# Move the row-maxima transpose to the transposed-scores PSUM bank and its evacuation from VectorE to ScalarE

A Trainium2 kernel in raw Bass, reviewed for correctness before it was run.

## The reference

~~~python
import numpy as np
import jax
import jax.numpy as jnp
def _softmax(x, axis=-1):
    return jax.nn.softmax(x, axis=axis)
def _gelu(x):
    return jax.nn.gelu(x, approximate=True)
def _silu(x):
    return jax.nn.silu(x)
def _sigmoid(x):
    return jax.nn.sigmoid(x)
def _layernorm(x, axis=-1, eps=1e-05):
    m = jnp.mean(x, axis=axis, keepdims=True)
    v = jnp.var(x, axis=axis, keepdims=True)
    return (x - m) / jnp.sqrt(v + eps)
def _scatter_add(tgt, idx, src, axis=0):
    return tgt.at[idx].add(src)
def _segment_sum(src, seg, n):
    return jax.ops.segment_sum(src, seg, n)
kernel_name = 'mk_seq_preln_d1_jaxref_r4_5c7816'
def setup_inputs(seed: int=0):
    np.random.seed(seed)
    _w = jnp.asarray
    def _L0_attn_setup():
        import jax, jax.numpy as jnp
        import numpy as np
        B, S, H = (2, 512, 512)
        NH, HD = (16, H // 16)
        WINDOW = 256
        THETA = 10000.0
        EPS = 1e-06
        def rmsnorm(x, w):
            var = jnp.mean(jnp.square(x), axis=-1, keepdims=True)
            return x * jax.lax.rsqrt(var + EPS) * w
        def rope(x, cos, sin):
            d2 = x.shape[-1] // 2
            x1, x2 = (x[..., :d2], x[..., d2:])
            c = cos[None, :, None, :]
            s = sin[None, :, None, :]
            return jnp.concatenate([x1 * c - x2 * s, x2 * c + x1 * s], axis=-1)
        key = jax.random.key(seed)
        k1, k2, k3 = jax.random.split(key, 3)
        sc = 1.0 / np.sqrt(H)
        return {'hidden_states': jax.random.normal(k1, (B, S, H), dtype=jnp.float32), 'Wqkv': jax.random.normal(k2, (H, 3 * H), dtype=jnp.float32) * sc, 'q_norm_w': jnp.ones((H,), dtype=jnp.float32), 'k_norm_w': jnp.ones((H,), dtype=jnp.float32), 'Wo': jax.random.normal(k3, (H, H), dtype=jnp.float32) * sc}
    _L0_attn_in = _L0_attn_setup()
    def _L0_ffn_setup():
        import jax, jax.numpy as jnp
        import numpy as np
        def ternary_quantize(t, threshold, scale):
            return jnp.where(t > threshold, scale, jnp.where(t < -threshold, -scale, 0.0)).astype(t.dtype)
        key = jax.random.key(seed)
        k1, k2, k3 = jax.random.split(key, 3)
        B, S, D = (4, 1024, 512)
        x = jax.random.normal(k1, (B, S, D), dtype=jnp.float32)
        weight = jax.random.normal(k2, (D, D), dtype=jnp.float32) * 0.02
        rram_variation = jax.random.normal(k3, (D, D), dtype=jnp.float32) * 0.05
        return {'x': x, 'weight': weight, 'rram_variation': rram_variation}
    _L0_ffn_in = _L0_ffn_setup()
    _d = {'L0_attn_hidden_states': _L0_attn_in['hidden_states'], 'L0_attn_Wqkv': _L0_attn_in['Wqkv'], 'L0_attn_q_norm_w': _L0_attn_in['q_norm_w'], 'L0_attn_k_norm_w': _L0_attn_in['k_norm_w'], 'L0_attn_Wo': _L0_attn_in['Wo'], 'L0_ffn_weight': _L0_ffn_in['weight'], 'L0_ffn_rram_variation': _L0_ffn_in['rram_variation']}
    _x0 = _d['L0_attn_hidden_states']
    _d['L0_attn_hidden_states'] = jax.random.normal(jax.random.fold_in(jax.random.key(seed), 1), (1, 2048, 512), dtype=_x0.dtype)
    del _x0
    return _d
def reference(L0_attn_hidden_states, L0_attn_Wqkv, L0_attn_q_norm_w, L0_attn_k_norm_w, L0_attn_Wo, L0_ffn_weight, L0_ffn_rram_variation):
    def _L0_attn_ref(hidden_states, Wqkv, q_norm_w, k_norm_w, Wo):
        import jax, jax.numpy as jnp
        import numpy as np
        B, S, H = (2, 512, 512)
        NH, HD = (16, H // 16)
        WINDOW = 256
        THETA = 10000.0
        EPS = 1e-06
        def rmsnorm(x, w):
            var = jnp.mean(jnp.square(x), axis=-1, keepdims=True)
            return x * jax.lax.rsqrt(var + EPS) * w
        def rope(x, cos, sin):
            d2 = x.shape[-1] // 2
            x1, x2 = (x[..., :d2], x[..., d2:])
            c = cos[None, :, None, :]
            s = sin[None, :, None, :]
            return jnp.concatenate([x1 * c - x2 * s, x2 * c + x1 * s], axis=-1)
        b, s, h = hidden_states.shape
        qkv = hidden_states @ Wqkv
        q, k, v = jnp.split(qkv, 3, axis=-1)
        q = rmsnorm(q, q_norm_w)
        k = rmsnorm(k, k_norm_w)
        q = q.reshape(b, s, NH, HD)
        k = k.reshape(b, s, NH, HD)
        v = v.reshape(b, s, NH, HD)
        inv_freq = 1.0 / THETA ** (jnp.arange(0, HD, 2, dtype=jnp.float32) / HD)
        freqs = jnp.arange(s, dtype=jnp.float32)[:, None] * inv_freq[None, :]
        cos, sin = (jnp.cos(freqs), jnp.sin(freqs))
        q = rope(q, cos, sin)
        k = rope(k, cos, sin)
        q_idx = jnp.arange(s)[:, None]
        k_idx = jnp.arange(s)[None, :]
        mask = (q_idx >= k_idx) & (q_idx - k_idx <= WINDOW - 1)
        scale = 1.0 / np.sqrt(HD)
        scores = jnp.einsum('bqhd,bkhd->bhqk', q, k) * scale
        scores = jnp.where(mask[None, None, :, :], scores, jnp.float32(-jnp.inf))
        probs = jax.nn.softmax(scores, axis=-1)
        o = jnp.einsum('bhqk,bkhd->bqhd', probs, v).reshape(b, s, h)
        return o @ Wo
    def _L0_ffn_ref(x, weight, rram_variation):
        import jax, jax.numpy as jnp
        import numpy as np
        def ternary_quantize(t, threshold, scale):
            return jnp.where(t > threshold, scale, jnp.where(t < -threshold, -scale, 0.0)).astype(t.dtype)
        TH_X, SC_X = (0.33, 0.5)
        TH_W, SC_W = (0.2, 0.6)
        x_q = ternary_quantize(x, TH_X, SC_X)
        w_q = ternary_quantize(weight, TH_W, SC_W)
        w_rram = w_q + rram_variation
        return jnp.einsum('bsd,od->bso', x_q, w_rram)
    x = L0_attn_hidden_states
    x = x + _L0_attn_ref(_layernorm(x, axis=-1), L0_attn_Wqkv, L0_attn_q_norm_w, L0_attn_k_norm_w, L0_attn_Wo)
    x = x + _L0_ffn_ref(_layernorm(x, axis=-1), L0_ffn_weight, L0_ffn_rram_variation)
    return x
_drawn_inputs = setup_inputs
def setup_inputs(seed=0):
    import zlib
    import numpy as np
    out = dict(_drawn_inputs(seed))
    spreads = {'L0_attn_q_norm_w': (1.0, 0.2), 'L0_attn_k_norm_w': (1.0, 0.2)}
    factors = {}
    for name, (base, spread) in spreads.items():
        noise = np.random.default_rng([zlib.crc32(name.encode()), seed]).standard_normal(out[name].shape)
        drawn = base * np.exp(spread * noise) if base else spread * noise
        out[name] = jnp.asarray(drawn.astype(out[name].dtype))
    for name, factor in factors.items():
        out[name] = (out[name] * factor).astype(out[name].dtype)
    return out
~~~

## The kernel before

This version passed the check below.

Parts that the change does not touch are left out, as marked.

~~~python
from contextlib import ExitStack
import numpy as np
import concourse.bass as bass
from concourse import mybir
F32 = mybir.dt.float32
F32R = mybir.dt.float32r
BF16 = mybir.dt.bfloat16
U32 = mybir.dt.uint32
ALU = mybir.AluOpType
ACT = mybir.ActivationFunctionType
AX_X = mybir.AxisListType.X
P = 128
SEQ, DIM = 2048, 512
HEADS, HEAD_DIM = 16, 32
HALF = HEAD_DIM // 2
WINDOW = 256
TILES = SEQ // P
CHUNKS = DIM // P
GROUP = 512
GT = GROUP // P
GROUPS = SEQ // GROUP
PAIRS = TILES // 2
STEPS = HEADS * PAIRS
STACKED = 3 * HEAD_DIM
NSTACK = 3
ST_LAG = 10
PV_LAG = 11
NPT = 5
LN_EPS, RMS_EPS, THETA = 1e-5, 1e-6, 10000.0
SCALE = 1.0 / float(np.sqrt(HEAD_DIM))
TH_X, SC_X, TH_W, SC_W = 0.33, 0.5, 0.2, 0.6
LOWEST = -3.0e38
def build(nc, x_d, wqkv_d, qkw_d, wo_d, wf_d, rram_d, cos_d, sin_d, ident_d, out_d):
    ctx = ExitStack()
    with ctx:
        def sb(name, shape, dt=F32):
            return ctx.enter_context(nc.sbuf_tensor(name, shape, dt))
        def steps(name):
            return ctx.enter_context(nc.semaphore(name))
        sum_scr = nc.dram_tensor("sum_scr", [2, HEADS, SEQ // 2], F32, kind="Internal").ap()
        rec_scr = nc.dram_tensor("rec_scr", [2, HEADS, SEQ // 2], F32, kind="Internal").ap()
        qk_scr = nc.dram_tensor("qk_scr", [2, HEADS, 3, HEAD_DIM, SEQ], F32, kind="Internal").ap()
        ones_scr = nc.dram_tensor("ones_scr", [1, SEQ], F32, kind="Internal").ap()
# ... lines 44 to 102 left out
        psum = ctx.enter_context(nc.psum_tensor("psum", [P, 8, 512], F32))
        BANK_XT, BANK_SUMS, BANK_PAIR, BANK_RMS = 0, 1, 2, 6
        BANK_ST, BANK_O = 4, 6
        BANK_WO, BANK_XQ, BANK_FFN = 0, 7, 5
        NWO = 5
# ... lines 108 to 150 left out
        def pair_free(engine, n):
# ... lines 152 to 157 left out
            else:
                engine.wait_ge(v_out, 4 * g + 2 * (p - 4) + 2)
        def qk_raw(p):
            if p < 2:
# ... lines 162 to 188 left out
        LOW_DVE = [8 * GROUPS - i for i in (8, 7, 4, 3)]
        M_TR = {4 * c + 5: c for c in range(2 * HEADS)}
        TERN = [36, 52, 68, 84]
        TERN_OPS = {t + 2 * i: (k, i) for k, t in enumerate(TERN) for i in range(4)}
        W_TR = {TERN[i // 2] + 8 + 6 * (i % 2): i for i in range(8)}
        STAGED = {4 * c + 5 + PV_LAG + 3 * (c == 0): c for c in range(2 * HEADS)}
        after = {2 * c + half: 32 * c + 29 + PV_LAG + 6 * half for c in range(CHUNKS) for half in range(2)}
        LOAD_SUMS = {n + 3 - u % 2: u for u, n in after.items()}
        RECIP = {n + 5 - u % 2: u for u, n in after.items()}
        STORE_RECS = {n + 6 - u % 2: u for u, n in after.items()}
        SPREAD = {n + 8 - u % 2: u for u, n in after.items()}
        DIVIDE = {n + 11 - u % 2 + 2 * q: 2 * u + q for u, n in after.items() for q in range(2)}
        EARLY_O = [STEPS - 3, STEPS + 1, STEPS + 5]
        SPLIT_O = [(0, 0), (0, 1), (0, 2), (1, 0), (1, 1), (1, 2), (0, 3), (1, 3)] + [
            (g, c) for g in (2, 3) for c in range(CHUNKS)]
        BY_DVE = (0, CHUNKS - 1)
        LATE_STORES = {6: 2, 12: 3, 18: 6, 22: 7}
        LAST = STEPS + 32
        WO_S = [16, 20, 24, 28]
        block = ctx.enter_context(nc.Block())
        @block.sync
        def _(eng):
# ... lines 211 to 221 left out
            def store_half(g, c):
                n = 8 * g + c
                qk, hg, half = c // 4, (c // 2) % 2, c % 2
                for s in range(3):
# ... lines 226 to 231 left out
                    stored = a_half if n < 8 * GROUPS - 4 else a_last
                    eng.dma_start(dst, f32(high_buffer(n) if high else low_buffer(n))).then_inc(stored[n % 4], 16)
            load_x(0)
            eng.dma_start(ident[:, :], ident_d).then_inc(a_const, 16)
# ... lines 236 to 242 left out
            eng.wait_ge(const_set, 4)
            eng.dma_start(ones_scr.rearrange("r (b t) -> (r b) t", t=P), ones[0:TILES, :]).then_inc(a_one, 16)
            eng.wait_ge(xhat, GT)
            load_x(1)
# ... lines 247 to 264 left out
            def prepare_stack(i):
# ... lines 266 to 268 left out
                else:
                    eng.wait_ge(v_mm, TILES)
                eng.dma_start(f32(k_stack[i][STACKED:STACKED + 1, :]), ones_scr).then_inc(a_ones[i], 16)
            def load_stack(h, half):
                i = h % NSTACK
                cols = slice(half_from(h), SEQ) if half else slice(0, half_from(h))
                if h >= NSTACK:
                    eng.wait_ge(st, TILES * (h - NSTACK) + TILES // 2 * (half + 1))
                for qk, stack in ((0, q_stack), (1, k_stack)):
                    eng.dma_start(f32(stack[i][0:STACKED, cols]),
# ... lines 279 to 295 left out
            for s in range(LAST):
                if s in M_TR:
                    c = M_TR[s]
                    h, half = divmod(c, 2)
                    eng.wait_ge(m_row, c + 1)
                    dst = q_stack[h % NSTACK][STACKED:STACKED + 1, 1024 * half:1024 * (half + 1)]
                    eng.dma_start(f32(dst), f32(max_rows[:, c % 2, :])).then_inc(a_rows[c % 2], 16)
                if s == 6:
                    load_stack(1, 1)
# ... lines 305 to 310 left out
                if s == 30:
                    for i in range(2, 4):
                        eng.wait_ge(a_half[i], 48 * (2 * GROUPS - 1))
                        eng.wait_ge(a_last[i], 48)
                if s % PAIRS == 6 and NSTACK <= s // PAIRS + 2 < HEADS:
                    load_stack(s // PAIRS + 2, 0)
                if s % PAIRS == 2 and NSTACK <= s // PAIRS + 1 < HEADS:
                    load_stack(s // PAIRS + 1, 1)
                if s in STAGED:
                    c = STAGED[s]
# ... lines 321 to 356 left out
                if s in (STEPS + PV_LAG + 2, STEPS + PV_LAG + 4):
                    eng.wait_ge(expd, 2 * STEPS)
                    eng.wait_ge(selected, 2 * STEPS - HEADS)
                    eng.wait_ge(pv, STEPS // 2)
                    for t in ((0, 1) if s == STEPS + PV_LAG + 2 else (2, 3)):
                        load_x3(t)
                if s + 6 in WO_S[2:]:
                    load_wo(WO_S.index(s + 6))
                if s + 8 in TERN:
# ... lines 366 to 371 left out
                    eng.dma_start(stage_w[:, k % 2, DIM:2 * DIM], rram_d[P * k:P * (k + 1), :]).then_inc(a_wraw2[k % 2], 16)
            for t in range(TILES):
                if t + 4 < TILES:
                    load_x3(t + 4)
                if t >= 3:
                    eng.wait_ge(out_s, t - 2)
                    eng.dma_start(out_tiles[t - 3], out_stage[:, (t - 3) % 4, :]).then_inc(a_out[(t - 3) % 4], 16)
            for t in range(TILES - 3, TILES):
                eng.wait_ge(out_s, t + 1)
                eng.dma_start(out_tiles[t], out_stage[:, t % 4, :]).then_inc(a_out[t % 4], 16)
            for i in range(4):
                eng.wait_ge(a_out[i], 16 * (TILES // 4))
        @block.tensor
        def _(eng):
            SPLIT = ((0, 0), (0, 1), (1, 0))
            def transpose_x(t):
# ... lines 388 to 391 left out
                for k in range(CHUNKS):
                    last = nc.tensor.transpose(psum[:, xt_bank(t), P * k:P * (k + 1)],
                                               x_hat[:, t % 2, P * k:P * (k + 1)], ident[:, :])
                last.then_inc(xtr, 1)
            def project_qk(g, p):
                n = 6 * g + p
                pair_free(eng, n)
                for half in range(2):
# ... lines 400 to 402 left out
                    for k in range(CHUNKS):
                        for a, b in SPLIT:
                            w = wqk[:, a, k, 256 * p + P * half:256 * p + P * (half + 1)]
                            last = nc.tensor.matmul(psum[:, BANK_PAIR + 2 * (n % 2) + half, :], w,
                                                    x_t[g % 2][:, b, k, :], start=(k == 0 and a + b == 0),
                                                    stop=(k == CHUNKS - 1 and a == 1))
                    last.then_inc(qk_mm, 1)
            def project_v(g, p, e):
# ... lines 411 to 416 left out
                for k in range(CHUNKS):
                    for a, b in SPLIT:
                        last = nc.tensor.matmul(psum[:, BANK_PAIR + 2 * (n % 2) + e, :],
                                                x_t[g % 2][:, b, k, P * i:P * (i + 1)],
                                                wv[:, a, k, :], start=(j == 0), stop=(j == 11))
                        j += 1
                last.then_inc(v_mm, 1)
            def sum_squares(g, s):
# ... lines 425 to 427 left out
                for i in range(GT):
                    last = nc.tensor.matmul(psum[:, BANK_SUMS, i:i + 1], sqsum[:, s, P * i:P * (i + 1)],
                                            ones[:, 0:1], start=True, stop=True)
                last.then_inc(sq_mm, 1)
            def spread_rms(g, s):
                eng.wait_ge(diag_s, GT * (2 * g + s) + GT)
                if g:
                    eng.wait_ge(scaled, 8 * (g - 1) + 4 * s + 4)
                nc.tensor.matmul(psum[:, BANK_RMS + s, :], ones[:, :], diag[:, s, :],
                                             start=True, stop=True).then_inc(rms_mm, 1)
            eng.wait_ge(a_const, 16)
# ... lines 439 to 441 left out
            for g in range(GROUPS):
# ... lines 443 to 454 left out
                for e in range(2):
                    project_v(g, 1, e)
                    if e == (1 if g + 1 < GROUPS else 0):
                        spread_rms(g, 1)
            def scores(n):
# ... lines 460 to 463 left out
                if j in (0, half_from(h) // (2 * P)):
                    half = int(j > 0)
                    eng.wait_ge(a_stack[h % NSTACK][half], 32 * (h // NSTACK + 1))
                if n >= 2:
                    eng.wait_ge(maxed, n - 1)
                elif n == 0:
                    eng.wait_ge(r_dev, 2 * GROUPS)
                    eng.wait_ge(xt_low, TILES)
                else:
                    eng.wait_ge(v_out, TILES - 2)
                qs, ks = q_stack[h % NSTACK], k_stack[h % NSTACK]
                for e in range(2):
                    qt = 2 * j + e
                    k0 = max(0, qt - 2)
                    last = nc.tensor.matmul(psum[:, 2 * (n % 2) + e, P * (k0 - qt + 2):3 * P],
                                            qs[0:STACKED, P * qt:P * (qt + 1)],
                                            ks[0:STACKED, P * k0:P * (qt + 1)], start=True, stop=True)
                last.then_inc(score, 1)
            def maxima_to_rows(c, s):
                h, half = divmod(c, 2)
                eng.wait_ge(maxed, 4 * c + 4)
                nc.tensor.transpose(psum[0:PAIRS, 2 * (s % 2), 3 * P:4 * P],
                                    f32(neg_max[:, h % 2, PAIRS * half:PAIRS * (half + 1)]), ident[:, :]).then_inc(m_tr, 1)
            def transpose_w(i):
                k, d0 = divmod(i, 2)
                eng.wait_ge(w_tern, 4 * k + 4)
                return k, 2 * d0
            def scores_t(n):
                h, j = head_pair(n)
                c = 2 * h + min(2 * j + 3, TILES - 1) // PAIRS
                eng.wait_ge(a_rows[c % 2], 16 * (c // 2 + 1))
                if n == 0:
                    eng.wait_ge(v_out, TILES)
                qs, ks = q_stack[h % NSTACK], k_stack[h % NSTACK]
                for e in range(2):
                    kt = 2 * j + e
                    if 2 * (n - 1) + e >= 0:
                        eng.wait_ge(expd, 2 * (n - 1) + e + 1)
                    q1 = min(TILES, kt + 3)
                    last = nc.tensor.matmul(psum[:, BANK_ST + e, 0:P * (q1 - kt)],
                                            ks[0:STACKED + 1, P * kt:P * (kt + 1)],
                                            qs[0:STACKED + 1, P * kt:P * q1], start=True, stop=True)
                    last.then_inc(st, 1)
            def products_of(jj):
                if jj == 0:
                    return [(0, 0, 1, True, True), (0, 1, 1, True, False), (1, 1, 1, False, True)]
                return [(2 * jj - 1, 2 * jj, 2, True, False), (2 * jj - 2, 2 * jj, 1, False, False),
                        (2 * jj + 1, 2 * jj + 1, 1, False, False), (2 * jj, 2 * jj, 2, False, True)]
            def times_v(n, part):
                h, j = head_pair(n)
                c = n // 4
                eng.wait_ge(selected, (2 * PAIRS - 1) * h + min(2 * (j - 1 + part) + 1, 2 * PAIRS - 2) + 1)
                if n % 4 == 1 and part == 0:
                    if c - 2 >= 0:
                        eng.wait_ge(staged, c - 1)
                    if n == 1:
                        eng.wait_ge(scaled, 8 * GROUPS)
                first = 2 * P * (n // 2 % 2)
                lanes = [products_of(j - 1), products_of(j)]
                for i in (2 * part, 2 * part + 1):
                    for lane in range(2):
                        if i >= len(lanes[lane]):
                            continue
                        kt, q0, width, start, stop = lanes[lane][i]
                        probs = prob[:, (n - j + kt // 2) % NPT, kt % 2, P * (q0 - kt):P * (q0 - kt + width)]
                        at = first + P * (q0 - 2 * (j - 1 + lane))
                        for r, w in ((2 * lane, v[:, kt, HEAD_DIM * h:HEAD_DIM * (h + 1)]),
                                     (2 * lane + 1, ones[:, 0:HEAD_DIM])):
                            last = nc.tensor.matmul(psum[32 * r:32 * r + 32, BANK_O + c % 2, at:at + P * width], w,
                                                    probs, start=start, stop=stop, tile_position=(0, 32 * r))
                if part:
                    last.then_inc(pv, 1)
            for s in range(STEPS + PV_LAG + 1):
                n = s - PV_LAG
                if n % 2 and 0 <= s - ST_LAG < STEPS:
                    scores_t(s - ST_LAG)
                if s < STEPS:
                    scores(s)
                else:
                    if s - 2 < STEPS:
                        eng.wait_ge(maxed, s - 1)
                if s in M_TR:
                    maxima_to_rows(M_TR[s], s)
                if s in W_TR:
                    k, d0 = transpose_w(W_TR[s])
                    for e in range(2):
                        last = nc.tensor.transpose(psum[:, 2 * (s % 2) + e, 3 * P:4 * P],
                                                   w_fold[:, k % 2, P * (d0 + e):P * (d0 + e + 1)], ident[:, :])
                    last.then_inc(w_tr, 1)
                if n % 2 == 0 and 0 <= s - ST_LAG < STEPS:
                    scores_t(s - ST_LAG)
                if n > 0 and n % 2 == 0:
                    for part in range(2):
                        times_v(n - 1, part)
            def project_o(t, chunks):
                g, i = divmod(t, GT)
                if chunks[0] == 0:
                    if t >= NWO:
                        eng.wait_ge(x1_s, t - NWO + 1)
                    elif t == 0:
                        eng.wait_ge(wo_high, CHUNKS)
                        eng.wait_ge(wo_low, CHUNKS)
                        eng.wait_ge(maxed, STEPS)
                        eng.wait_ge(expd, 2 * STEPS)
                for c in chunks:
                    n = SPLIT_O.index((g, c))
                    eng.wait_ge(o_high, n + 1)
                    if (g, c) == BY_DVE:
                        eng.wait_ge(o_low_dve, 1)
                    else:
                        eng.wait_ge(o_low, n - (n > SPLIT_O.index(BY_DVE)) + 1)
                    for a, b in SPLIT:
                        last = nc.tensor.matmul(psum[:, BANK_WO + t % NWO, :],
                                                o_split[g % 2][:, a, c, P * i:P * (i + 1)], wo[:, b, c, :],
                                                start=(c == 0 and a + b == 0), stop=(c == CHUNKS - 1 and a == 1))
                if chunks[-1] == CHUNKS - 1:
                    last.then_inc(wo_mm, 1)
            def transpose_xq(t):
# ... lines 582 to 586 left out
                for c in range(CHUNKS):
                    last = nc.tensor.transpose(psum[:, BANK_XQ, 0:DIM // 2].bitcast(BF16)[:, P * c:P * (c + 1)],
                                               xq[:, t % 6, P * c:P * (c + 1)], ident_bf[:, :])
                last.then_inc(xq_tr, 1)
            def ffn(t):
# ... lines 592 to 594 left out
                if t >= 2:
                    eng.wait_ge(out_s, t - 1)
                else:
                    eng.wait_ge(expd, 2 * STEPS)
                j = 0
                for c in range(CHUNKS):
                    for a in range(2):
                        last = nc.tensor.matmul(psum[:, BANK_FFN + t % 2, :], xq_t[t % 2][:, c, :], wf[:, a, c, :],
                                                start=(j == 0), stop=(j == 7))
                        j += 1
                last.then_inc(ffn_mm, 1)
            eng.wait_ge(m_row, 2 * HEADS)
            for t in range(NWO):
                project_o(t, range(CHUNKS - 1))
            for t in range(TILES + 6):
                if t < TILES:
                    project_o(t, range(CHUNKS - 1 if t < NWO else 0, CHUNKS))
                if 0 <= t - 5 < TILES:
                    transpose_xq(t - 5)
                if 0 <= t - 6 < TILES:
                    ffn(t - 6)
        @block.scalar
        def _(eng):
# ... lines 618 to 623 left out
            def high_x(t):
                eng.wait_ge(xtr, t + 1)
                g, i = divmod(t, GT)
                if g >= 2:
                    eng.wait_ge(v_mm, GT * (g - 2) + 4)
                nc.scalar.copy(x_t[g % 2][:, 0, :, P * i:P * (i + 1)],
                                            psum[:, xt_bank(t), :].rearrange("p (k t) -> p k t", k=CHUNKS)).then_inc(xt_high, 1)
            def squares(g, p):
                for half in range(2):
# ... lines 633 to 635 left out
                    if m >= 0:
                        eng.wait_ge(sq_added, (3 * (m // 2) + (0 if m % 2 == 0 else 2)) + 1)
                    nc.scalar.activation(square[:, half, :],
                                                      psum[:, BANK_PAIR + 2 * ((6 * g + p) % 2) + half, :],
# ... lines 640 to 647 left out
            def evacuate_v(g, p, e):
                t = GT * g + 2 * p + e
                eng.wait_ge(v_mm, t + 1)
                nc.scalar.copy(v[:, t, :], psum[:, BANK_PAIR + 2 * ((6 * g + 4 + p) % 2) + e, :]).then_inc(v_out, 1)
            def high_qk(g, c):
                n = 8 * g + c
                eng.wait_ge(scaled, n + 1)
                buffer_free(eng, n)
                nc.scalar.copy(high_buffer(n), f32(low_buffer(n))).then_inc(q_high, 1)
            ln_sqrt(0)
            def high_w(p):
                eng.wait_ge(a_wqk[p], 16)
                for raw, kept in w_halves(p):
                    nc.scalar.copy(kept(0), raw).then_inc(w_high, 1)
            high_w(0)
            for t in range(GT):
                high_x(t)
            high_w(1)
            for g in range(GROUPS):
                if g + 1 < GROUPS:
                    ln_sqrt(g + 1)
                for p in range(4):
# ... lines 670 to 672 left out
                    if g + 1 < GROUPS:
                        high_x(GT * (g + 1) + p)
                    if p < 2 and g:
                        high_qk(g - 1, 4 + 2 * p)
                        high_qk(g - 1, 5 + 2 * p)
                    if p < 2 and g == 0:
                        high_w(2 + p)
                    if p == 2 and g == 0:
                        eng.wait_ge(a_wv, 16)
                        for k in range(CHUNKS):
                            nc.scalar.copy(wv[:, 0, k, :], v_raw[:, k, :]).then_inc(wv_high, 1)
                for e in range(2):
                    evacuate_v(g, 0, e)
                    high_qk(g, 2 * e)
                    high_qk(g, 2 * e + 1)
                rms_sqrt(g, 1)
                for e in range(2):
                    evacuate_v(g, 1, e)
                    if g + 1 == GROUPS:
                        high_qk(g, 4 + 2 * e)
                        high_qk(g, 5 + 2 * e)
            nc.scalar.activation(exp_ready[:, :], ln_bias[:, 0:1], ACT.Exp)
            def exponentials(n):
                h, j = head_pair(n)
                if (n - NPT + 1) // 2 >= 0:
                    eng.wait_ge(pv, (n - NPT + 1) // 2 + 1)
                if n == 0:
                    eng.wait_ge(xtr, TILES)
                    eng.wait_ge(roped, 16 * GROUPS)
                for e in range(2):
                    eng.wait_ge(st, 2 * n + e + 1)
                    cols = P * min(3, TILES - 2 * j - e)
                    nc.scalar.activation(prob[:, n % NPT, e, 0:cols], psum[:, BANK_ST + e, 0:cols],
                                                   ACT.Exp, scale=SCALE).then_inc(expd, 1)
            def stage(c):
                eng.wait_ge(pv, 2 * c + 2)
                if c >= 2:
                    eng.wait_ge(a_stage[c % 2], 48 * (c // 2))
                if c == 0:
                    for i in range(2, 4):
                        eng.wait_ge(a_half[i], 48 * (2 * GROUPS - 1))
                nc.scalar.copy(o_stage[:, c % 2, :], psum[:, BANK_O + c % 2, :]).then_inc(staged, 1)
            def high_o(g, chunks):
                for c in chunks:
                    eng.wait_ge(o_done, GROUPS * c + g + 1)
                    if g < 2 and c == 0:
                        eng.wait_ge(st, TILES * (HEADS - 2 + g))
                    if g >= 2:
                        eng.wait_ge(wo_mm, GT * (g - 2) + 4)
                    nc.scalar.copy(o_split[g % 2][:, 0, c, :], o_t[:, c, GROUP * g:GROUP * (g + 1)]).then_inc(o_high, 1)
            for s in range(STEPS + PV_LAG + 3):
                at_end = s >= STEPS
                if s in STAGED and at_end:
                    stage(STAGED[s])
                if 0 <= s - ST_LAG < STEPS:
                    exponentials(s - ST_LAG)
                if s in STAGED and not at_end:
                    stage(STAGED[s])
                if s in EARLY_O:
                    high_o(0, [EARLY_O.index(s)])
                if s in WO_S:
                    k = WO_S.index(s)
                    eng.wait_ge(a_wraw[k % 2], 16 * (k // 2 + 1))
                    eng.wait_ge(a_last[k], 48)
                    nc.scalar.copy(wo[:, 0, k, :], stage_w[:, k % 2, 0:DIM]).then_inc(wo_high, 1)
            high_o(1, range(CHUNKS - 1))
            high_o(0, [CHUNKS - 1])
            high_o(1, [CHUNKS - 1])
            copies = {u + 3 if u < 5 else u + 5: u for u in range(TILES)}
            splits = {1: (2, range(CHUNKS - 1)), 5: (2, [CHUNKS - 1]), 8: (3, range(CHUNKS))}
            for t in range(TILES + 5):
                if t in copies:
                    u = copies[t]
                    eng.wait_ge(xq_tr, u + 1)
                    if u - 2 >= 0:
                        eng.wait_ge(ffn_mm, u - 1)
                    nc.scalar.copy(
                        xq_t[u % 2][:, :, :],
                        psum[:, BANK_XQ, 0:DIM // 2].bitcast(BF16).rearrange("p (c t) -> p c t", c=CHUNKS)).then_inc(xq_out, 1)
                if t in splits:
                    high_o(*splits[t])
                if t < TILES:
                    eng.wait_ge(aggr3, t + 1)
                    if t - 4 >= 0:
# ... lines 757 to 760 left out
        def _(eng):
# ... lines 762 to 778 left out
            def add_squares(g, p):
                s = p // 2
                eng.wait_ge(squared, 8 * g + 2 * p + 2)
                if p % 2 == 0:
                    if g:
                        eng.wait_ge(sq_mm, 2 * (g - 1) + s + 1)
                    nc.gpsimd.tensor_tensor(sqsum[:, s, :], square[:, 0, :], square[:, 1, :], ALU.add).then_inc(sq_added, 1)
                else:
                    for half in range(2):
                        n = 6 * g + 3 * s + 1 + half
# ... lines 789 to 797 left out
            for g in range(GROUPS):
                for p in range(4):
                    add_squares(g, p)
                    rotate(g, p)
                    if p < 2 and g:
                        low_qk(g - 1, 4 + 2 * p)
                        low_qk(g - 1, 5 + 2 * p)
# ... lines 805 to 812 left out
            for n in range(STEPS):
                if n + ST_LAG - 2 in EARLY_O:
                    low_o(0, EARLY_O.index(n + ST_LAG - 2))
                h, j = head_pair(n)
                eng.wait_ge(expd, 2 * n + 2)
                near = prob[:, n % NPT, :, 0:P]
                nc.gpsimd.affine_select(out=near, in_=near, compare_op=ALU.is_ge, fill=0.0, base=0,
                                                      pattern=[[0, 2], [1, P]], channel_multiplier=-1).then_inc(selected, 1)
                if j < PAIRS - 1:
                    far = prob[:, n % NPT, :, 2 * P:3 * P]
                    nc.gpsimd.affine_select(out=far, in_=far, compare_op=ALU.is_ge, fill=0.0,
# ... lines 824 to 838 left out
        def _(eng):
# ... lines 840 to 915 left out
            for g in range(GROUPS):
# ... lines 917 to 923 left out
                for p in range(4):
                    rope_products(g, p)
                    if more:
                        low_x(t + p)
                        if p < 2:
                            normalise(t + 2 + p)
                    if p < 2 and g:
                        scale_qk(g - 1, 4 + 2 * p)
                        scale_qk(g - 1, 5 + 2 * p)
                    if p < 2 and g == 0:
                        low_w(2 + p)
                    if p == 2 and g == 0:
                        for k in range(CHUNKS):
                            eng.wait_ge(wv_high, k + 1)
                            vec.tensor_tensor(wv[:, 1, k, :], v_raw[:, k, :], f32(wv[:, 0, k, :]),
                                                          ALU.subtract).then_inc(wv_low, 1)
                    if p == 2:
                        rms_recip(g, 0)
                for c in range(4):
                    scale_qk(g, c)
                if not more:
                    low_qk(LOW_DVE[:2])
                rms_recip(g, 1)
            def fill(h):
                if h == 0:
                    eng.wait_ge(r_dev, 2 * GROUPS)
                else:
                    eng.wait_ge(maxed, PAIRS * h - 1)
                vec.memset(psum[:, 0:2, 0:P], LOWEST).then_inc(filled, 1)
            def merge(n):
                eng.wait_ge(score, n + 1)
                if n in M_TR:
                    eng.wait_ge(m_tr, M_TR[n] + 1)
                if n in W_TR:
                    eng.wait_ge(w_tr, W_TR[n] + 1)
                vec.copy_predicated(psum[:, 2 * (n % 2):2 * (n % 2) + 2, 0:P], mask[:, :, :].bitcast(U32),
                                                psum[:, 2 * (n % 2):2 * (n % 2) + 2, 2 * P:3 * P]).then_inc(merged, 1)
            def maximum(n):
                h, j = head_pair(n)
                slot = 2 * (n % 2)
                eng.wait_ge(merged, n + 1)
                if h >= 2 and j % 4 == 0:
                    eng.wait_ge(m_tr, 2 * (h - 2) + j // 4 + 1)
                if j == 0:
                    vec.tensor_reduce(neg_max[:, h % 2, 0:1], psum[:, slot, 0:P], axis=AX_X, op=ALU.max, negate=True)
                    vec.tensor_reduce(neg_max[:, h % 2, 1:2], psum[:, slot + 1, 0:2 * P], axis=AX_X,
                                                 op=ALU.max, negate=True).then_inc(maxed, 1)
                else:
                    vec.tensor_reduce(neg_max[:, h % 2, 2 * j:2 * j + 2], psum[:, slot:slot + 2, 0:2 * P],
                                                 axis=AX_X, op=ALU.max, negate=True).then_inc(maxed, 1)
            def evacuate_rows(c, s):
                eng.wait_ge(m_tr, c + 1)
                if c >= 2:
                    eng.wait_ge(a_rows[c % 2], 16 * (c // 2))
                vec.tensor_copy(max_rows[:, c % 2, :], psum[0:PAIRS, 2 * (s % 2), 3 * P:4 * P]).then_inc(m_row, 1)
            def ternary_w(k, i):
                w, var, fold = stage_w[:, k % 2, 0:DIM], stage_w[:, k % 2, DIM:2 * DIM], w_fold[:, k % 2, :]
                if i == 0:
                    eng.wait_ge(a_wraw2[k % 2], 32 * (k // 2 + 1))
                    if k >= 2:
                        eng.wait_ge(w_tr, 2 * (k - 2) + 2)
                if 4 * k + i - 1 >= 0:
                    eng.wait_ge(w_tern, 4 * k + i)
                if i == 0:
                    vec.tensor_scalar(fold, w, TH_W, SC_W, ALU.is_gt, ALU.mult).then_inc(w_tern, 1)
                elif i == 1:
                    vec.tensor_scalar(w, w, -TH_W, SC_W, ALU.is_lt, ALU.mult).then_inc(w_tern, 1)
                elif i == 2:
                    vec.tensor_tensor(fold, fold, w, ALU.subtract).then_inc(w_tern, 1)
                else:
                    vec.tensor_tensor(fold, fold, var, ALU.add).then_inc(w_tern, 1)
            def split_wf(i, s):
                k, d0 = i // 2, 2 * (i % 2)
                eng.wait_ge(w_tr, i + 1)
                for e in range(2):
                    src = psum[:, 2 * (s % 2) + e, 3 * P:4 * P]
# ... lines 1000 to 1005 left out
                eng.wait_ge(a_sums[u % 2], 16 * (u // 2 + 1))
                if u - 2 >= 0:
                    eng.wait_ge(a_recs[u % 2], 16 * (u // 2))
                vec.reciprocal(recs[:, u % 2, :], sums[:, u % 2, :]).then_inc(recd, 1)
            def divide(i):
                c, g = divmod(i, GROUPS)
                cols = slice(GROUP * g, GROUP * (g + 1))
                eng.wait_ge(a_bc[i // 2 % 2], 64 * (i // 4 + 1))
                vec.tensor_tensor(o_t[:, c, cols], o_t[:, c, cols], rec_bc[:, cols], ALU.mult).then_inc(o_done, 1)
            def finish_projections(s):
                for c in ((4, 5), (6, 7))[s]:
                    scale_qk(GROUPS - 1, c)
                if s == 0:
                    low_qk(LOW_DVE[2:])
            late = GROUPS * CHUNKS - 2
            eng.wait_ge(mask_set, 1)
            fill(0)
            finish_projections(0)
            for s in range(LAST):
                if s < STEPS:
                    merge(s)
                if s in M_TR:
                    evacuate_rows(M_TR[s], s)
                if s in W_TR:
                    split_wf(W_TR[s], s)
                if s < STEPS:
                    maximum(s)
                    if s % PAIRS == PAIRS - 2 and s // PAIRS + 1 < HEADS:
                        fill(s // PAIRS + 1)
                if s in WO_S:
                    k = WO_S.index(s)
                    eng.wait_ge(wo_high, k + 1)
                    vec.tensor_tensor(wo[:, 1, k, :], stage_w[:, k % 2, 0:DIM], f32(wo[:, 0, k, :]),
                                                  ALU.subtract).then_inc(wo_low, 1)
                if s in TERN_OPS:
                    ternary_w(*TERN_OPS[s])
                if s in RECIP:
                    recip_sums(RECIP[s])
                if s in DIVIDE and DIVIDE[s] < late:
                    divide(DIVIDE[s])
                    if DIVIDE[s] == late - 1:
                        eng.wait_ge(o_high, SPLIT_O.index(BY_DVE) + 1)
                        vec.tensor_tensor(o_split[0][:, 1, CHUNKS - 1, :], o_t[:, CHUNKS - 1, 0:GROUP],
                                                         f32(o_split[0][:, 0, CHUNKS - 1, :]), ALU.subtract).then_inc(o_low_dve, 1)
# ... lines 1050 to 1079 left out
            def result(t):
# ... lines 1081 to 1083 left out
                vec.tensor_tensor(out_stage[:, t % 4, :], psum[:, BANK_FFN + t % 2, :], x1[:, t % 8, :],
                                             ALU.add).then_inc(out_s, 1)
            for t in range(TILES + 6):
                if t < TILES:
                    residual(t)
                if 0 <= t - 1 < TILES:
                    quantise(t - 1)
                if 0 <= t - 6 < TILES:
                    result(t - 6)
def kernel(L0_attn_hidden_states, L0_attn_Wqkv, L0_attn_q_norm_w, L0_attn_k_norm_w, L0_attn_Wo, L0_ffn_weight,
# ... lines 1094 to 1099 left out
    cos = np.tile(np.cos(angle).astype(f4), (P // HALF, 1))
    sin = np.tile(np.sin(angle).astype(f4), (P // HALF, 1))
# ... lines 1102 to 1113 left out
    args = [nc.dram_tensor(f"in_{n}", a.shape, mybir.dt.from_np(a.dtype), kind="ExternalInput").ap()
            for n, a in arrays.items()]
    out = nc.dram_tensor("out", (SEQ, DIM), F32, kind="ExternalOutput").ap()
# ... lines 1117 to 1120 left out
~~~

## The change

The change relieves VectorE in the attention loop by having ScalarE copy the transposed negative row maxima out of PSUM. The 8x128 transpose now uses the spare columns 384:512 of bank `BANK_ST + 1`, not those of the score banks. From step 13 on it is issued inside `scores_t`, after the bank's previous exponential is known to be done, and ScalarE evacuates it right after that step's exponentials. `merge` therefore no longer waits for the transpose.

~~~diff
--- before.py
+++ after.py
@@ -481,9 +481,15 @@
                 last.then_inc(score, 1)
             def maxima_to_rows(c, s):
                 h, half = divmod(c, 2)
                 eng.wait_ge(maxed, 4 * c + 4)
-                nc.tensor.transpose(psum[0:PAIRS, 2 * (s % 2), 3 * P:4 * P],
+                if s <= ST_LAG:
+                    eng.wait_ge(v_out, TILES)
+                    if c:
+                        eng.wait_ge(m_row, c)
+                else:
+                    eng.wait_ge(expd, 2 * (s - ST_LAG))
+                nc.tensor.transpose(psum[0:PAIRS, BANK_ST + 1, 3 * P:4 * P],
                                     f32(neg_max[:, h % 2, PAIRS * half:PAIRS * (half + 1)]), ident[:, :]).then_inc(m_tr, 1)
             def transpose_w(i):
                 k, d0 = divmod(i, 2)
                 eng.wait_ge(w_tern, 4 * k + 4)
@@ -499,8 +505,10 @@
                     kt = 2 * j + e
                     if 2 * (n - 1) + e >= 0:
                         eng.wait_ge(expd, 2 * (n - 1) + e + 1)
                     q1 = min(TILES, kt + 3)
+                    if e and n + ST_LAG in M_TR:
+                        maxima_to_rows(M_TR[n + ST_LAG], n + ST_LAG)
                     last = nc.tensor.matmul(psum[:, BANK_ST + e, 0:P * (q1 - kt)],
                                             ks[0:STACKED + 1, P * kt:P * (kt + 1)],
                                             qs[0:STACKED + 1, P * kt:P * q1], start=True, stop=True)
                     last.then_inc(st, 1)
@@ -541,9 +549,9 @@
                     scores(s)
                 else:
                     if s - 2 < STEPS:
                         eng.wait_ge(maxed, s - 1)
-                if s in M_TR:
+                if s in M_TR and s < ST_LAG:
                     maxima_to_rows(M_TR[s], s)
                 if s in W_TR:
                     k, d0 = transpose_w(W_TR[s])
                     for e in range(2):
@@ -703,8 +711,13 @@
                     eng.wait_ge(st, 2 * n + e + 1)
                     cols = P * min(3, TILES - 2 * j - e)
                     nc.scalar.activation(prob[:, n % NPT, e, 0:cols], psum[:, BANK_ST + e, 0:cols],
                                                    ACT.Exp, scale=SCALE).then_inc(expd, 1)
+            def evacuate_rows(c):
+                eng.wait_ge(m_tr, c + 1)
+                if c >= 2:
+                    eng.wait_ge(a_rows[c % 2], 16 * (c // 2))
+                nc.scalar.copy(max_rows[:, c % 2, :], psum[0:PAIRS, BANK_ST + 1, 3 * P:4 * P]).then_inc(m_row, 1)
             def stage(c):
                 eng.wait_ge(pv, 2 * c + 2)
                 if c >= 2:
                     eng.wait_ge(a_stage[c % 2], 48 * (c // 2))
@@ -725,8 +738,10 @@
                 if s in STAGED and at_end:
                     stage(STAGED[s])
                 if 0 <= s - ST_LAG < STEPS:
                     exponentials(s - ST_LAG)
+                if s in M_TR:
+                    evacuate_rows(M_TR[s])
                 if s in STAGED and not at_end:
                     stage(STAGED[s])
                 if s in EARLY_O:
                     high_o(0, [EARLY_O.index(s)])
@@ -951,10 +966,8 @@
                     eng.wait_ge(maxed, PAIRS * h - 1)
                 vec.memset(psum[:, 0:2, 0:P], LOWEST).then_inc(filled, 1)
             def merge(n):
                 eng.wait_ge(score, n + 1)
-                if n in M_TR:
-                    eng.wait_ge(m_tr, M_TR[n] + 1)
                 if n in W_TR:
                     eng.wait_ge(w_tr, W_TR[n] + 1)
                 vec.copy_predicated(psum[:, 2 * (n % 2):2 * (n % 2) + 2, 0:P], mask[:, :, :].bitcast(U32),
                                                 psum[:, 2 * (n % 2):2 * (n % 2) + 2, 2 * P:3 * P]).then_inc(merged, 1)
@@ -970,13 +983,8 @@
                                                  op=ALU.max, negate=True).then_inc(maxed, 1)
                 else:
                     vec.tensor_reduce(neg_max[:, h % 2, 2 * j:2 * j + 2], psum[:, slot:slot + 2, 0:2 * P],
                                                  axis=AX_X, op=ALU.max, negate=True).then_inc(maxed, 1)
-            def evacuate_rows(c, s):
-                eng.wait_ge(m_tr, c + 1)
-                if c >= 2:
-                    eng.wait_ge(a_rows[c % 2], 16 * (c // 2))
-                vec.tensor_copy(max_rows[:, c % 2, :], psum[0:PAIRS, 2 * (s % 2), 3 * P:4 * P]).then_inc(m_row, 1)
             def ternary_w(k, i):
                 w, var, fold = stage_w[:, k % 2, 0:DIM], stage_w[:, k % 2, DIM:2 * DIM], w_fold[:, k % 2, :]
                 if i == 0:
                     eng.wait_ge(a_wraw2[k % 2], 32 * (k // 2 + 1))
@@ -1023,10 +1031,8 @@
             finish_projections(0)
             for s in range(LAST):
                 if s < STEPS:
                     merge(s)
-                if s in M_TR:
-                    evacuate_rows(M_TR[s], s)
                 if s in W_TR:
                     split_wf(W_TR[s], s)
                 if s < STEPS:
                     maximum(s)
~~~

## The check

The check is the build for the chip, then a run in the instruction-level simulator with its race detector on. The run must end, and the outputs must be finite and agree with the reference within bounds. The ways it can end:

A. it passes
B. a data race: two accesses to the same memory (SBUF, PSUM or DRAM) that nothing orders, a PSUM bank conflict among them
C. a semaphore race: a wait that different increments can meet, or an increment or clear that is not ordered with a wait and can change what the wait sees
D. deadlock or hang: instructions wait on each other for ever, whether the build finds the cycle, the simulator stops, or the run times out
E. NaN or inf turns up in an output or on the way
F. wrong values: finite, but they differ from the reference by more than the check allows
G. a read of memory that was never written or still holds another tile's data, or an access out of bounds
H. the build refuses the kernel: no space, an operand or instruction that the hardware rules do not allow, or a check of the builder such as low-precision accumulation
I. the chip stops the program with an error

## The review, before the run

**Bank 5 (`BANK_ST + 1`): least trust.** In the loop it now has four users. PE writes scores to columns 0:384 on all partitions, and writes the transpose to columns 384:512 on partitions 0:8. ScalarE reads each of them.

The bytes are disjoint. Per the Trainium skill's PSUM page, though, two engines in the same bank and 32-partition quadrant collide whatever the columns. The old code respected this: `merge` waited on `m_tr` although it touched only columns 0:384.

- **Transpose after older exponentials: safe.** For c=2, s=13, n=3, both `scores_t` (e=1) and `maxima_to_rows` wait for `expd` >= 6, so exponentials 0..2 have finished.
- **Evacuation after the same step's matmul: safe.** `exponentials(3)` waits `st` >= 8 and comes before `evacuate_rows(2)` on ScalarE.
- **Next matmul after the evacuation: not ordered.** ScalarE runs `exponentials(s - ST_LAG)` and then `evacuate_rows(M_TR[s])`.
  - At s=14, `scores_t(4)` with e=1 waits only `expd` >= 8. The last exponential of pair 3 supplies that, before the evacuation runs.
  - PE may write bank 5, quadrant 0, while ScalarE reads it.
  - The `a_rows` wait does not help. `scores_t(4c-4)` asks for row chunk c-1, one behind: n=4 needs c=1 and n=8 needs c=2.
  - The `times_v` call in between waits on `selected` for older pairs, and for some pairs on `staged`. Neither follows this evacuation.
  - The hole recurs for c=2..31.
- **Start of the loop: also open.** c=1 is transposed at s=9. At s=10, `scores_t(0)` runs with `2 * (n - 1) + e` = -1 for e=1, so there is no `expd` wait at all. It needs only chunk 0's rows and `v_out`. Only the e=0 matmul into bank 4 separates the transpose from the write into bank 5, while `evacuate_rows(1)` starts on `m_tr` >= 2. Overlap in time is likely here.
- c=0 is safe: the next write to bank 5 is the transpose of c=1, which waits `m_row` >= 1.

A wait on `m_row` >= c+1 before the following e=1 matmul would close both holes. No such line exists; PE's only other `m_row` wait comes after the loop.

**Same bytes, successive transposes: safe.** From c=2 on, the transpose waits on exponentials that ScalarE issues after the earlier evacuation; the transpose of c=1 waits `m_row` >= 1.

**Bank 5 before and after the loop: safe.** `v_out` >= 16 covers the projections' last use. `ffn` waits `expd` >= 256, which lies past the evacuation of c=31 at s=129.

**Counts: safe.** M_TR covers s=5..129, 32 chunks. Two are issued directly (s=5, 9) and 30 inside `scores_t(3..119)`, all with odd n. ScalarE's loop reaches s=141. `m_tr` and `m_row` each reach 32, with one incrementing engine each.

**Deadlock: none found.** The transpose at s needs `maxed` >= s-1, already required by that step's `scores` (or the explicit wait at s=129). SP's `m_row` wait at s depends on ScalarE work of step s or earlier. Chunk c's rows are first needed four or five steps later.

**`max_rows` and `neg_max`: safe.** `a_rows[c % 2]` >= 16*(c//2) guards reuse by ScalarE. `maximum` still waits on `m_tr` for the head two back.

**Removed `merge` wait: safe.** The transpose no longer touches banks 0..3, and the `w_tr` guard remains.

**Operands and numerics: safe.** ScalarE may read PSUM and write SBUF, and the shapes are unchanged. `start=True` clears bits, not data, so columns 384:512 survive the following matmul. The same negated maxima reach softmax.

The main doubt is whether the detector works by bank here, since byte ranges alone would pass.

A 14%, B 77%, C 2%, D 3%, E 0.5%, F 1%, G 1%, H 1%, I 0.5%

Forecast: B.

## The result

The version failed with a data race.

~~~text
PsumBankConflict: PSUM bank conflict (core 0): Activation READ(psum) and the earlier PE WRITE(psum) both use PSUM bank 5, partitions 0-31, and nothing orders them: the earlier instruction is PE instruction #704 and engine Activation is only synchronized with PE instructions through #702. Two engines may not access one 2048-byte PSUM bank within the same 32-partition quadrant at the same time, reads included and whether or not their bytes overlap (here partitions 0-127 on PE and 0-7 on Activation): the bank is one single-ported RAM per partition and the hardware does not arbitrate. On trn2 the NEFF runs to completion and NRT reports TRAINIUM_NC_ERROR_TYPE_PSUM_COLLISION (NRT_EXEC_COMPLETED_WITH_ERR, code 1004), a colliding read can return corrupted data and a colliding Activation or DVE write is mostly dropped; measured for every pairing of a PE write, an Activation read or write and a DVE read or write in one block, clean across quadrants and across banks. Order the two with a semaphore wait, or put them on different banks. (neuron-cc's scheduler fences such pairs, in a pass concourse does not run; Tile serializes the accesses to each PSUM bank.)
Prior Instruction I-1610 :  PE Matmult out=[dt.float32@psum_set+2560:[[4096, 128], [1, 384]]] in=[dt.float32r@region_w_set+128:[[12288, 97], [1, 384]], dt.float32r@region_w_set+2176:[[12288, 97], [1, 128]]] start_tensor_calc=True stop_tensor_calc=True tile_size=(128, 128) tile_position=(0, 0)  update:S[st]++1
Current Instruction I-4828 : ACT TensorCopy wait:S[m_tr]>=2 out=[dt.float32r@max_rows_set+128:[[256, 8], [1, 128]]] in=[dt.float32@psum_set+2944:[[4096, 8], [1, 128]]]  update:S[m_row]++1
~~~

## The repair

A later version passed the same check. Against the failing version:

~~~diff
--- before.py
+++ after.py
@@ -500,18 +500,22 @@
                 eng.wait_ge(a_rows[c % 2], 16 * (c // 2 + 1))
                 if n == 0:
                     eng.wait_ge(v_out, TILES)
                 qs, ks = q_stack[h % NSTACK], k_stack[h % NSTACK]
                 for e in range(2):
                     kt = 2 * j + e
                     if 2 * (n - 1) + e >= 0:
                         eng.wait_ge(expd, 2 * (n - 1) + e + 1)
                     q1 = min(TILES, kt + 3)
+                    if e and n == 0:
+                        eng.wait_ge(m_row, 2)
+                    if e and n - 1 + ST_LAG in M_TR:
+                        eng.wait_ge(m_row, M_TR[n - 1 + ST_LAG] + 1)
                     if e and n + ST_LAG in M_TR:
                         maxima_to_rows(M_TR[n + ST_LAG], n + ST_LAG)
                     last = nc.tensor.matmul(psum[:, BANK_ST + e, 0:P * (q1 - kt)],
                                             ks[0:STACKED + 1, P * kt:P * (kt + 1)],
                                             qs[0:STACKED + 1, P * kt:P * q1], start=True, stop=True)
                     last.then_inc(st, 1)
             def products_of(jj):
                 if jj == 0:
                     return [(0, 0, 1, True, True), (0, 1, 1, True, False), (1, 1, 1, False, True)]
~~~

## Why

The fault is a missing order between a ScalarE read and the PE write that follows it in PSUM bank 5. The change sends the transpose of the row maxima to `psum[0:PAIRS, BANK_ST + 1, 3 * P:4 * P]`. ScalarE evacuates it with `nc.scalar.copy(max_rows[:, c % 2, :], ...)`. The next score matmul into the same bank, `psum[:, BANK_ST + e, ...]` with e=1, has no wait on that copy.

The message can be placed exactly.
- The copy waits `m_tr` >= 2 and writes `max_rows_set+128`, so it is `evacuate_rows(1)`. Its source `psum_set+2944` is 5 * 512 + 384, the spare columns of bank 5.
- The PE write is at `psum_set+2560`, column 0 of bank 5, 384 columns wide, with 97 contraction rows (`STACKED + 1`). That is a `scores_t` matmul with e=1. The moving offset 128 fits kt=1, so n=0.

On PE, chunk 1 is transposed at s=9, because `M_TR` maps 4 * 1 + 5 to 1 and 9 < `ST_LAG`. At s=10, `n = s - PV_LAG` is -1, and -1 % 2 is 1, so `scores_t(0)` comes first in the step. The order is therefore transpose, e=0 matmul, e=1 matmul. This fits #702 for the transpose and #704 for the e=1 matmul, with the unprinted #703 between them, and the text "only synchronized with PE instructions through #702": `m_tr` covers the transpose and nothing later.

The e=1 matmul is not held back either.
- `if 2 * (n - 1) + e >= 0` evaluates to -1 >= 0, so there is no `expd` wait.
- The `a_rows` wait asks for chunk 0, since min(3, 15) // 8 is 0.
- `v_out` >= `TILES` concerns the projections.

ScalarE's copy needs only `m_tr` >= 2, and for c=1 the `a_rows` guard is skipped. Neither instruction follows the other by any semaphore. The bytes are disjoint (columns 0:384 against 384:512), but partitions 0-7 and 0-127 share quadrant 0 of one bank, which is what the check judges.

By reading, the same hole recurs for chunks 2 to 31. `scores_t(4c-4)` with e=1 waits for `expd` >= 8c-8, and the exponentials that satisfy it are issued just before `evacuate_rows(c)`. The run stopped at the first conflict, so it does not show these.

The repair's general line removes the fault: `if e and n - 1 + ST_LAG in M_TR:` followed by `eng.wait_ge(m_row, M_TR[n - 1 + ST_LAG] + 1)`. The condition holds for n = 4c-4, that is n = 0, 4, ..., 120 for c = 1 to 31. `m_row` is raised by the ScalarE copy itself, so the PE write starts only after the read has completed. Chunk 0 needs nothing new: the next PE write to bank 5 is chunk 1's transpose, which already waits `m_row` >= 1.

The other added pair, `if e and n == 0:` with `eng.wait_ge(m_row, 2)`, is redundant. At n=0 the general condition tests 9, which is in `M_TR` with value 1, and so waits for `m_row` >= 2 as well. No run separates the two pairs; the general line alone is not run.

This is a cure and does not merely silence the check: a real wait now orders the two accesses. It adds no cycle, since in the printed code the copy depends on work of its own step or earlier steps while the wait stands one step later, and the repaired version passed. The repair changes nothing else.

## On a chip

Yes, harm is possible on a chip. The Trainium skill's page "PSUM — Partial Sum Buffer" reports measured collisions for a TensorE write against a ScalarE read in one bank and quadrant even at disjoint columns: the run ends with status 1004 and the colliding read mostly returns wrong data, here row maxima. That the two overlap in time here is plausible from the code, with one matmul between the transpose and the write, unless PE is held at the `a_rows` wait for chunk 0; no chip run is shown.

## The review in hindsight

The review was right, and it named the very pair that the tool reported. The deciding step was evaluating the guard at its edge: "`scores_t(0)` runs with `2 * (n - 1) + e` = -1 for e=1, so there is no `expd` wait at all", together with the finding that the `a_rows` wait covers only chunk 0.

It also treated the bank and quadrant as the unit of conflict, and took the old `merge` wait on `m_tr` as a sign that the previous code did so too. The wait it proposed, `m_row` >= c+1 before the following e=1 matmul, is the one in the repair.

It had no real flaw. It listed the recurring hole for chunks 2 to 31 ahead of the start-of-loop hole, and the run stopped at the latter. The recurring hole follows from the code but was never itself reported.

## What to carry to other kernels

When a small result is moved into the spare columns of a PSUM bank, list every engine that touches that bank and quadrant, and order each read against the next write as well as against the write before it; disjoint columns do not help. A wait on an earlier instruction of the reading engine does not cover a later read that the same engine issues after it. Evaluate guarded waits at the first trips, where a condition such as `2 * (n - 1) + e >= 0` drops the wait altogether.
